# A change to a kernel

A Trainium2 kernel in raw Bass. Each change is traced through the code before it is run; then its result is given, and at the end why.

## The inputs

From the reference program:

~~~python
kernel_name = 'mk_adj_preln_d1_adj_256_a331c0'
_drawn_inputs = setup_inputs
def setup_inputs(seed: int = 0):
    np.random.seed(seed)
    _w = jnp.asarray
    def _rec_inputs():
        import jax
        import jax.numpy as jnp
        _gk = jax.random.key(seed)
        x = -0.0005146 + 1 * jax.random.normal(jax.random.fold_in(_gk, 1), (8, 2048, 256), jnp.float32)
        _w = (1.0 + jnp.arange(2048, dtype=jnp.float32)) ** -0.5
        _w = _w / _w.mean()
        _pij = jnp.clip(0.00195312 * _w[:, None] * _w[None, :], 0.0, 1.0)
        _a = jax.random.uniform(jax.random.fold_in(_gk, 2), (8, 2048, 2048)) < _pij
        adj = _a.astype(jnp.int32)
        return x, adj
    x, adj = _rec_inputs()
    def _L0_gnn_setup():
        import jax, jax.numpy as jnp
        import numpy as np
        B, N, C, OUT, S = (4, 2048, 256, 256, 25)
        DENSITY = 0.008
        key = jax.random.key(seed)
        kA, kX, kW = jax.random.split(key, 3)
        A = jax.random.bernoulli(kA, DENSITY, (B, N, N)).astype(jnp.int32)
        X = jax.random.normal(kX, (B, N, C), dtype=jnp.float32)
        W = jax.random.normal(kW, (2 * C, OUT), dtype=jnp.float32) * np.float32(1.0 / np.sqrt(2 * C))
        b = jnp.zeros((OUT,), dtype=jnp.float32)
        return {'A': A, 'X': X, 'W': W, 'b': b}
    _L0_gnn_all = _L0_gnn_setup()
    _L0_gnn_in = {k: v for k, v in _L0_gnn_all.items() if k in ('W', 'b', )}
    del _L0_gnn_all
    return {
        "x": x,
        "adj": adj,
        "L0_gnn_W": _L0_gnn_in["W"],
        "L0_gnn_b": _L0_gnn_in["b"],
    }
def setup_inputs(seed=0):
    import zlib
    import numpy as np
    out = dict(_drawn_inputs(seed))
    spreads = {'L0_gnn_b': (0.0, 0.1)}
    factors = {}
    for name, (base, spread) in spreads.items():
        noise = np.random.default_rng([zlib.crc32(name.encode()), seed]).standard_normal(out[name].shape)
        drawn = base * np.exp(spread * noise) if base else spread * noise
        out[name] = jnp.asarray(drawn.astype(out[name].dtype))
    for name, factor in factors.items():
        out[name] = (out[name] * factor).astype(out[name].dtype)
    return out
~~~

## The kernel

This version passes the check below. Parts that the changes do not touch are left out, as marked.

~~~python
from contextlib import ExitStack
import concourse.bass as bass
from concourse import mybir
ALU = mybir.AluOpType
ACT = mybir.ActivationFunctionType
F32 = mybir.dt.float32
BF16 = mybir.dt.bfloat16
I32 = mybir.dt.int32
U32 = mybir.dt.uint32
I16 = mybir.dt.int16
U16 = mybir.dt.uint16
I8 = mybir.dt.int8
U8 = mybir.dt.uint8
AX_X = mybir.AxisListType.X
P = 128
S = 25
LIGHT = 8
GROUP = 16
QT = 4
RING_A, RING_B = 8, 2
SINGLE = 8
RING_ADJ, RING_AGG = 3, 3
SKIP = 1 << 20
CREDIT = 32
EPS = 1e-5
def value(batch, per_batch, more):
    return batch * per_batch + more
def due(level):
    return not isinstance(level, int) or level > 0
def user_before(n, ring, per_batch):
# ... lines 31 to 40 left out
def build(nc, x, adj, w, b, out):
    B, N, C = x.shape
    OUT = w.shape[1]
    NT = N // P
    NQ = NT // QT
    NG = N // GROUP
    WORDS = N // 32
    KC = 2 * C // P
    NV = S + 1
    NSLOT = S - 1
    NGRP = (NSLOT - SINGLE) // 4
    COLS = 2 * LIGHT + 2
    HG = 32
    assert NT == 16 and NG == P and C == OUT == 256 and KC == 4
    x_rows = x.rearrange("b (t p) c -> b p t c", p=P)
    out_rows = out.rearrange("b (t p) c -> b p t c", p=P)
    adj_rows = adj.rearrange("b (t p) j -> b t p j", p=P)
    h_dram = [nc.dram_tensor(f"h_table{i}", [N, C], F32).ap() for i in range(2)]
    agg_dram = [nc.dram_tensor(f"agg_table{i}", [N, C], F32).ap() for i in range(2)]
    bits_dram = nc.dram_tensor("bits_table", [N, WORDS], U32).ap()
# ... lines 61 to 63 left out
    with ExitStack() as ctx:
        def sb(name, shape, dt):
            return ctx.enter_context(nc.sbuf_tensor(name, shape, dt))
        def ps(name, shape):
            return ctx.enter_context(nc.psum_tensor(name, shape, F32))
        def sem(name):
            return ctx.enter_context(nc.semaphore(name))
        ident = sb("ident", [P, P], F32)
        before = sb("before", [P, P], BF16)
# ... lines 73 to 87 left out
        tile_no = sb("tile_no", [P, NT], F32)
        xs = sb("xs", [P, 2, NT, C], F32)
        adj_in = sb("adj_in", [P, RING_ADJ, N], I32)
        signs = sb("signs", [P, 2, QT, N], I8)
        work_a = sb("work_a", [P, QT * N // 8], U32)
        work_b = sb("work_b", [P, QT * N // 8], U32)
# ... lines 94 to 146 left out
        const_dve = sem("const_dve")
        x_landed = [sem(f"x_landed{i}") for i in range(NQ)]
        adj_landed = [sem(f"adj_landed{i}") for i in range(RING_ADJ)]
        signed = sem("signed")
        pack_step = sem("pack_step")
        signs_used = sem("signs_used")
        bits_packed = sem("bits_packed")
        bits_stored = sem("bits_stored")
# ... lines 155 to 169 left out
        idx_ready = sem("idx_ready")
        bufs_zeroed = sem("bufs_zeroed")
        agg_zeroed = sem("agg_zeroed")
        gathered_first = sem("gathered_first")
        gathered = [sem(f"gathered{i}") for i in range(RING_A)]
        slot_maxed = sem("slot_maxed")
        group_step = sem("group_step")
        rest_maxed = sem("rest_maxed")
        scattered = [sem(f"scattered{i}") for i in range(NQ)]
        agg_landed = [sem(f"agg_landed{i}") for i in range(NQ)]
        h_ready = sem("h_ready")
        turned = sem("turned")
        joined = sem("joined")
        y_ready = sem("y_ready")
        y_copied = sem("y_copied")
        y_added = sem("y_added")
        out_stored = [sem(f"out_stored{i}") for i in range(NQ)]
        passed_pool, passed_dve, passed_act, passed_pe = [sem(f"passed_{e}") for e in ("pool", "dve", "act", "pe")]
        block = ctx.enter_context(nc.Block())
        @block.sync
        def _(sp):
            sp.dma_start(w_sb[:, :, :], w.rearrange("(k p) n -> p k n", p=P)).then_inc(const_landed, 16)
            sp.dma_start(b_sb[:, :], b.rearrange("(a n) -> a n", a=1)).then_inc(const_landed, 16)
            def load_x(nb, par):
                for q in range(NQ):
                    if due(level := value(nb, 16, -16)):
                        sp.wait_ge(out_stored[q], level)
                    sp.dma_start(xs[:, par, q * QT:(q + 1) * QT, :],
                                 x_rows[nb, :, q * QT:(q + 1) * QT, :]).then_inc(x_landed[q], 16)
            def load_adj(nb, t0, t1):
                for t in range(t0, t1):
                    if due(level := value(nb, NT, user_before(t, RING_ADJ, NT) + 1)):
                        sp.wait_ge(signed, level)
                    sp.dma_start(adj_in[:, t % RING_ADJ, :], adj_rows[nb, t]).then_inc(adj_landed[t % RING_ADJ], 16)
            def iteration(i, par, with_next=True):
                load_adj(i + 1, 8, NT)
                if with_next:
                    load_adj(i + 2, 0, RING_ADJ)
                load_x(i + 1, 1 - par)
                if with_next:
                    load_adj(i + 2, RING_ADJ, 8)
            load_adj(0, 0, 8)
            iteration(-1, 1)
            iteration(0, 0)
            with sp.Fori(0, B // 2 - 2) as pair:
                iteration(pair * 2 + 1, 1)
                iteration(pair * 2 + 2, 0)
            iteration(B - 3, 1)
            iteration(B - 2, 0, with_next=False)
            sp.wait_ge(bits_stored, B * 16)
            for s in out_stored:
                sp.wait_ge(s, B * 16)
            for s in h_stored:
                sp.wait_ge(s, B * 16 * NQ)
            for s in scattered:
                sp.wait_ge(s, B * 16 * QT)
        @block.gpsimd
        def _(pool):
            g = nc.gpsimd
            g.iota(iota_i[:, :], pattern=[[1, P]], base=0, channel_multiplier=0).then_inc(const_pool, 1)
            g.iota(position[:, :], pattern=[[1, N]], base=0, channel_multiplier=0).then_inc(const_pool, 1)
            g.iota(row_in_tile[:, :], pattern=[[0, 1]], base=0, channel_multiplier=1,
                   allow_small_or_imprecise_dtypes=True).then_inc(const_pool, 1)
            g.memset(ident[:, :], 0.0).then_inc(const_pool, 1)
            g.memset(before[:, :], 0.0).then_inc(const_pool, 1)
            pool.wait_ge(const_pool, 5)
            g.affine_select(out=ident[:, :], in_=ident[:, :], compare_op=ALU.not_equal, fill=1.0, base=0,
# ... lines 237 to 239 left out
            def gather(dst, par, column, s):
                pool.indirect_dma_start(dst, None, h_dram[par], bass.IndirectOffsetOnAxis(ap=column, axis=0),
                                        bounds_check=N - 1, oob_is_err=False).then_inc(s, 16)
            def past_two(n, one):
# ... lines 244 to 258 left out
            def heavy(i, par):
# ... lines 260 to 264 left out
                with pool.If(n > 0):
                    for t in range(NT):
                        with pool.If(n > t // 2):
                            pool.indirect_dma_start(
                                heavy_bits[:, t, :], None, bits_dram,
                                bass.IndirectOffsetOnAxis(ap=perm[:, par, t:t + 1], axis=0),
                                bounds_check=N - 1, oob_is_err=False).then_inc(heavy_landed, 16)
                    pool.sem_inc(passed_pool, 1)
            def scatter(b_, par):
# ... lines 274 to 277 left out
                for t in range(NT):
                    pool.indirect_dma_start(
                        agg_dram[par], bass.IndirectOffsetOnAxis(ap=perm[:, par, t:t + 1], axis=0),
                        agg[:, t, :], None, bounds_check=N - 1, oob_is_err=False,
                    ).then_inc(scattered[t // QT], 16)
            def first_slot(i, par):
                n = pool.value_load(n_tiles[0:1, par, S - 1:S], min_val=0, max_val=NT)
                def one(t):
                    if t % QT == 0:
                        pool.wait_ge(agg_zeroed, value(i, NQ, t // QT + 1))
                        pool.sem_inc(passed_pool, 1)
                    gather(agg[:, t, :], par, idx[:, par, 0, t:t + 1], gathered_first)
# ... lines 290 to 296 left out
            def one_slot(i, par, k):
# ... lines 298 to 302 left out
                with pool.If(n > 0):
# ... lines 304 to 311 left out
                    pool.sem_inc(passed_pool, 1)
            def four_slots(i, par, g):
                k0 = SINGLE + 1 + 4 * g
                n = pool.value_load(n_tiles[0:1, par, S - 1 - k0:S - k0], min_val=0, max_val=NT)
                def four(t):
                    for k in range(k0, k0 + 4):
                        gather(buf_a[:, (k - 1) % RING_A, t, :], par, idx[:, par, k, t:t + 1],
                               gathered[(k - 1) % RING_A])
                with pool.If(n > 0):
                    pool.wait_ge(slot_maxed, value(i, NSLOT, k0 + 3 - RING_A))
                    pool.sem_inc(passed_pool, 1)
                    four(0)
                    with pool.If(n > 1):
                        four(1)
                    with pool.If(n > 2):
                        for k in range(k0, k0 + 4):
                            if k - RING_B < k0:
                                pool.wait_ge(slot_maxed, value(i, NSLOT, min(k - RING_B, k0 - 1)))
                            else:
                                pool.wait_ge(rest_maxed, pool.snap(rest_done, min_val=0, max_val=60000) + (k - RING_B - k0 + 1))
                            pool.sem_inc(passed_pool, 1)
                            past_two(n, lambda t: gather(buf_b[:, k % RING_B, t - 2, :], par, idx[:, par, k, t:t + 1],
                                                         gathered[(k - 1) % RING_A]))
                        pool.reg_add(rest_done, rest_done, 4)
                    pool.sem_inc(passed_pool, 1)
            def slots(i, par):
                pool.wait_ge(idx_ready, value(i, 1, 1))
                pool.sem_inc(passed_pool, 1)
                for s in h_stored:
                    pool.wait_ge(s, value(i, 16 * NQ, 16 * NQ))
                    pool.sem_inc(passed_pool, 1)
                first_slot(i, par)
# ... lines 344 to 347 left out
                for g4 in range(NGRP):
                    four_slots(i, par, g4)
            def iteration(i, par, with_next=True):
                slots(i, par)
                if with_next:
                    heavy(i + 1, 1 - par)
                scatter(i, par)
            rest_done = pool.alloc_register("rest_done")
            pool.reg_mov(rest_done, 0)
            heavy(0, 0)
            iteration(0, 0)
            with pool.Fori(0, B // 2 - 1) as pair:
                iteration(pair * 2 + 1, 1)
                iteration(pair * 2 + 2, 0)
            iteration(B - 1, 1, with_next=False)
        @block.scalar
        def _(act):
            a = nc.scalar
            act.wait_ge(const_dve, 10)
            act.wait_ge(const_landed, 32)
            def zero_bufs(i):
                if due(level := value(i, NSLOT, 0)):
                    act.wait_ge(slot_maxed, level)
                    act.sem_inc(passed_act, 1)
                zb = zeros[:, :].unsqueeze(1)
                a.activation(buf_a[:, :, :, :].rearrange("p r t c -> p (r t) c"),
                             zb.to_broadcast([P, RING_A * 2, C]), ACT.Copy)
                a.activation(buf_b[:, :, :, :].rearrange("p r t c -> p (r t) c"),
                             zb.to_broadcast([P, RING_B * (NT - 2), C]), ACT.Copy).then_inc(bufs_zeroed, 1)
            def zero_agg(i):
                for q in range(NQ):
                    if due(level := value(i, 16 * QT, 0)):
                        act.wait_ge(scattered[q], level)
                    a.activation(agg[:, q * QT:(q + 1) * QT, :],
                                 zeros[:, :].unsqueeze(1).to_broadcast([P, QT, C]),
                                 ACT.Copy).then_inc(agg_zeroed, 1)
            def sign_quad(nb, q):
                if due(level := value(nb, NQ, q - 1)):
                    act.wait_ge(signs_used, level)
                for t in range(q * QT, (q + 1) * QT):
                    act.wait_ge(adj_landed[t % RING_ADJ],
                                value(nb, 16 * len(range(t % RING_ADJ, NT, RING_ADJ)), 16 * (t // RING_ADJ) + 16))
                    a.activation(
                        signs[:, q % 2, t % QT, :].rearrange("p (w j e) -> p w e j", j=8, e=4),
                        adj_in[:, t % RING_ADJ, :].rearrange("p (w e j) -> p w e j", e=4, j=8),
                        ACT.Sign).then_inc(signed, 1)
            def store_bits(nb):
                act.wait_ge(bits_packed, value(nb, NQ, NQ))
                act.sem_inc(passed_act, 1)
                if due(level := value(nb, 1, 0)):
                    act.wait_ge(idx_ready, level)
                    act.sem_inc(passed_act, 1)
                act.dma_start(bits_rows, bits[:, :, :]).then_inc(bits_stored, 16)
            def norm(nb, par, half):
                t0, t1 = half * NT // 2, (half + 1) * NT // 2
                act.wait_ge(stats_ready, value(nb, 2, half + 1))
                a.activation(std[:, t0:t1], mean_var[:, t0:t1, 1], ACT.Sqrt, bias=eps[:, :]).then_inc(std_ready, 1)
                if due(level := value(nb, NSLOT, -NSLOT)):
                    act.wait_ge(slot_maxed, level)
                    act.sem_inc(passed_act, 1)
                act.wait_ge(norm_ready, value(nb, 2, half + 1))
                act.sem_inc(passed_act, 1)
                for pair_t in range(t0 // 2, t1 // 2):
                    if due(level := value(nb, 16 * NQ, 16 * (pair_t // 2))):
                        act.wait_ge(h_stored[pair_t % 2], level)
                        act.sem_inc(passed_act, 1)
                    for t in range(2 * pair_t, 2 * pair_t + 2):
                        a.activation(h_out[:, pair_t % 2, t % 2, :], xs[:, par, t, :], ACT.Relu,
                                     bias=shift[:, par, t:t + 1], scale=rstd[:, par, t:t + 1]).then_inc(h_written, 1)
                    act.wait_ge(h_written, value(nb, NT, 2 * pair_t + 2))
                    act.sem_inc(passed_act, 1)
                    act.dma_start(h_rows[par][:, 2 * pair_t:2 * pair_t + 2, :],
                                  h_out[:, pair_t % 2, :, :]).then_inc(h_stored[pair_t % 2], 16)
            def load_agg(b_, par, q):
                if q == 0:
                    for s in scattered:
                        act.wait_ge(s, value(b_, 16 * QT, 16 * QT))
                        act.sem_inc(passed_act, 1)
                act.wait_ge(y_added, value(b_, NQ, user_before(q, RING_AGG, NQ) + 1 + CREDIT))
                act.sem_inc(passed_act, 1)
                act.dma_start(agg_in[:, q % RING_AGG, :, :], agg_rows[par][:, q * QT:(q + 1) * QT, :]).then_inc(agg_landed[q], 16)
            def h_again(b_, par, t):
                act.wait_ge(turned, value(b_, NT, t - 1 + CREDIT))
                a.activation(h_tile[:, t % 2, :], xs[:, par, t, :], ACT.Relu, bias=shift[:, par, t:t + 1],
                             scale=rstd[:, par, t:t + 1]).then_inc(h_ready, 1)
            def join(b_, t):
                act.wait_ge(y_ready, value(b_, NT, t - 1 + CREDIT))
                act.wait_ge(turned, value(b_, NT, t + 1 + CREDIT))
                act.sem_inc(passed_act, 1)
                a.activation(joined_t[:, t % 2, :], turned_ps[t % 2][:, :], ACT.Copy).then_inc(joined, 1)
            def relu_y(b_, t):
                act.wait_ge(y_ready, value(b_, NT, t + 1 + CREDIT))
                a.activation(agg_in[:, t // QT % RING_AGG, t % QT, :], y_ps[t % 2][:, :], ACT.Relu).then_inc(y_copied, 1)
            def store_out(b_, par, q):
                act.wait_ge(y_added, value(b_, NQ, q + 1 + CREDIT))
                act.sem_inc(passed_act, 1)
                act.dma_start(out_rows[b_, :, q * QT:(q + 1) * QT, :],
                              xs[:, par, q * QT:(q + 1) * QT, :]).then_inc(out_stored[q], 16)
            def quad_c(b_, par, q):
                if 0 < q < NQ - 1:
                    load_agg(b_, par, q + 1)
                h_again(b_, par, q * QT)
                for t in range(q * QT, (q + 1) * QT):
                    if t + 1 < (q + 1) * QT:
                        h_again(b_, par, t + 1)
                    join(b_, t)
                    if t > q * QT:
                        relu_y(b_, t - 1)
                relu_y(b_, t)
            def iteration(i, par, with_a=True, with_next=True, with_b=True, with_c=True):
                other = 1 - par
                if with_b:
                    zero_agg(i)
                if with_c:
                    load_agg(i - 1, other, 0)
                    load_agg(i - 1, other, 1)
                if with_b:
                    zero_bufs(i)
                if with_c:
                    quad_c(i - 1, other, 0)
                if with_a:
                    sign_quad(i + 1, 2)
                if with_c:
                    quad_c(i - 1, other, 1)
                    store_out(i - 1, other, 0)
                if with_a:
                    sign_quad(i + 1, 3)
                if with_c:
                    quad_c(i - 1, other, 2)
                    store_out(i - 1, other, 1)
                    quad_c(i - 1, other, 3)
                    store_out(i - 1, other, 2)
                if with_a:
                    norm(i + 1, other, 0)
                if with_c:
                    store_out(i - 1, other, 3)
                if with_a:
                    norm(i + 1, other, 1)
                    store_bits(i + 1)
                    if with_next:
                        sign_quad(i + 2, 0)
                        sign_quad(i + 2, 1)
            act.sem_inc(joined, CREDIT)
            act.sem_inc(y_copied, CREDIT)
            sign_quad(0, 0)
            sign_quad(0, 1)
            iteration(-1, 1, with_b=False, with_c=False)
            iteration(0, 0, with_c=False)
            with act.Fori(0, B // 2 - 2) as pair:
                iteration(pair * 2 + 1, 1)
                iteration(pair * 2 + 2, 0)
            iteration(B - 3, 1)
            iteration(B - 2, 0, with_next=False)
            iteration(B - 1, 1, with_a=False)
            iteration(B, 0, with_a=False, with_b=False)
        @block.tensor
        def _(pe):
            pe.wait_ge(const_pool, 7)
            pe.wait_ge(const_dve, 10)
            pe.wait_ge(const_landed, 32)
            def turn(b_, t):
                pe.wait_ge(joined, value(b_, NT, t - 1 + CREDIT))
                pe.wait_ge(h_ready, value(b_, NT, t + 1))
                pe.sem_inc(passed_pe, 1)
                if t % QT == 0:
                    pe.wait_ge(agg_landed[t // QT], value(b_, 16, 16))
                    pe.sem_inc(passed_pe, 1)
                for c in range(KC):
                    src = h_tile[:, t % 2, c * P:(c + 1) * P] if c < 2 else agg_in[:, t // QT % RING_AGG, t % QT, (c - 2) * P:(c - 1) * P]
# ... lines 517 to 527 left out
            def products(b_):
                for q in range(NQ):
                    for t in range(q * QT, (q + 1) * QT):
                        turn(b_, t)
                        if t % QT:
                            multiply(b_, t - 1)
                    multiply(b_, t)
            def rank_rows(nb):
                pe.wait_ge(onehot_ready, value(nb, 1, 1))
                flat = onehot[:, :, :].rearrange("p v t -> p (v t)")
                nc.tensor.matmul(before_ps[:, :], before[:, :], flat, start=True, stop=True)
                nc.tensor.matmul(total_ps[:, :], ones_bf[:, :], flat, start=True, stop=True).then_inc(hist_ready, 1)
                for s in range(NT):
                    pe.wait_ge(select_ready, value(nb, NT, s + 1))
                    for d in range(NT):
                        last = nc.tensor.matmul(
                            ranked_ps[:, d * COLS:(d + 1) * COLS], select[:, s % 2, d * P:(d + 1) * P],
                            carried[:, s, :], start=(s == 0 and d == 0), stop=(s == NT - 1), skip_group_check=True)
                    last.then_inc(carried_step, 1)
            pe.sem_inc(turned, CREDIT)
            pe.sem_inc(y_ready, CREDIT)
            rank_rows(0)
            rank_rows(1)
            with pe.Fori(0, B // 2 - 1) as pair:
                products(pair * 2)
                rank_rows(pair * 2 + 2)
                products(pair * 2 + 1)
                rank_rows(pair * 2 + 3)
            products(B - 2)
            products(B - 1)
        @block.vector
        def _(dve):
# ... lines 560 to 592 left out
            PACK = 7
            def pack_quad(nb, q):
                def step(n):
                    return value(nb, PACK * NQ, PACK * q + n)
                s = signs[:, q % 2, :, :].rearrange("p t n -> p (t n)").bitcast(U32)
                dve.wait_ge(signed, value(nb, NT, (q + 1) * QT))
                v.tensor_scalar(s, s, 0x01010101, None, ALU.bitwise_and).then_inc(pack_step, 1)
                if due(level := value(nb, NQ, q)):
                    dve.wait_ge(found_ready, level)
                    dve.sem_inc(passed_dve, 1)
                dve.wait_ge(pack_step, step(1))
                two = s.rearrange("p (n two) -> p n two", two=2)
                v.scalar_tensor_tensor(half1, two[:, :, 1], 1, two[:, :, 0], ALU.logical_shift_left,
                                       ALU.bitwise_or).then_inc(pack_step, 1)
                dve.wait_ge(pack_step, step(2))
                dve.sem_inc(passed_dve, 1)
                dve.sem_inc(signs_used, 1)
                two = half1.rearrange("p (n two) -> p n two", two=2)
                v.scalar_tensor_tensor(half2, two[:, :, 1], 2, two[:, :, 0], ALU.logical_shift_left,
                                       ALU.bitwise_or).then_inc(pack_step, 1)
                if q == 0:
                    if due(level := value(nb, 16, 0)):
                        dve.wait_ge(bits_stored, level)
                dve.wait_ge(pack_step, step(3))
                dve.sem_inc(passed_dve, 1)
                two = half2.rearrange("p (n two) -> p n two", two=2)
                quad = bits[:, q * QT:(q + 1) * QT, :]
                v.scalar_tensor_tensor(quad.rearrange("p t w -> p (t w)"), two[:, :, 1], 4, two[:, :, 0],
                                       ALU.logical_shift_left, ALU.bitwise_or).then_inc(pack_step, 1)
                dve.wait_ge(pack_step, step(4))
                dve.sem_inc(passed_dve, 1)
                dve.sem_inc(bits_packed, 1)
                v.scalar_tensor_tensor(keys[:, :, :], quad.bitcast(U16), 128.0,
                                       group_no[:, :].unsqueeze(1).to_broadcast([P, QT, NG]),
                                       ALU.mult, ALU.add).then_inc(pack_step, 1)
                dve.wait_ge(pack_step, step(5))
                dve.sem_inc(passed_dve, 1)
                for t in range(QT):
                    ins = v.max(top_groups[:, t, :], keys[:, t, :])
                ins.then_inc(pack_step, 1)
                dve.wait_ge(pack_step, step(6))
                v.tensor_tensor(cand[:, :, :, :].rearrange("p t g i -> p (t g) i"),
                                top_groups[:, :, :].rearrange("p t g -> p (t g)").unsqueeze(2).to_broadcast([P, QT * 8, GROUP]),
                                pick[:, :].unsqueeze(1).to_broadcast([P, QT * 8, GROUP]),
                                ALU.bitwise_and).then_inc(pack_step, 1)
                dve.wait_ge(pack_step, step(7))
                dve.sem_inc(passed_dve, 1)
                for t in range(QT):
                    ins = v.max(found[:, q * QT + t, :], cand[:, t, :, :].rearrange("p g i -> p (g i)"))
                ins.then_inc(found_ready, 1)
            NORM = 6
            def norm_stats(nb, par, half):
                t0, t1 = half * NT // 2, (half + 1) * NT // 2
                for q in range(2 * half, 2 * half + 2):
                    dve.wait_ge(x_landed[q], value(nb, 16, 16))
                    dve.sem_inc(passed_dve, 1)
                for t in range(t0, t1):
                    ins = v.bn_stats(stats[:, t, :], xs[:, par, t, :])
                ins.then_inc(norm_step, 1)
                if due(level := value(nb, 2, half - 1)):
                    dve.wait_ge(std_ready, level)
                    dve.sem_inc(passed_dve, 1)
                dve.wait_ge(norm_step, value(nb, NORM, 3 * half + 1))
                dve.sem_inc(passed_dve, 1)
                for t in range(t0, t1):
                    ins = v.bn_aggr(mean_var[:, t, :], stats[:, t, :])
                ins.then_inc(stats_ready, 1)
            def norm_scale(nb, par, half):
                t0, t1 = half * NT // 2, (half + 1) * NT // 2
                if due(level := value(nb, NT, -NT)):
                    dve.wait_ge(h_ready, level)
                    dve.sem_inc(passed_dve, 1)
                dve.wait_ge(std_ready, value(nb, 2, half + 1))
                v.reciprocal(rstd[:, par, t0:t1], std[:, t0:t1]).then_inc(norm_step, 1)
                dve.wait_ge(norm_step, value(nb, NORM, 3 * half + 2))
                v.scalar_tensor_tensor(shift[:, par, t0:t1], mean_var[:, t0:t1, 0], -1.0, rstd[:, par, t0:t1], ALU.mult,
                                       ALU.mult).then_inc(norm_step, 1)
                dve.wait_ge(norm_step, value(nb, NORM, 3 * half + 3))
                dve.sem_inc(norm_ready, 1)
            RANK = 34
            def count_rows(nb, steps):
                f2 = found[:, :, :].rearrange("p t k -> p (t k)")
                dve.wait_ge(found_ready, value(nb, NQ, NQ))
                dve.sem_inc(passed_dve, 1)
                v.tensor_copy(found_f[:, :], f2).then_inc(found_step, steps.up())
                dve.wait_ge(found_step, steps.now)
                dve.sem_inc(passed_dve, 1)
                v.tensor_scalar(found_f[:, :].bitcast(I32), found_f[:, :].bitcast(I32), 23, None,
                                     ALU.logical_shift_right).then_inc(found_step, steps.up())
                v.tensor_scalar(f2, f2, 127, None, ALU.bitwise_and).then_inc(found_step, steps.up())
                dve.wait_ge(found_step, steps.now)
                dve.sem_inc(passed_dve, 1)
                if due(level := value(nb, NT, 0)):
                    dve.wait_ge(carried_step, level)
                v.tensor_copy(carried[:, :, 0:LIGHT], found[:, :, :]).then_inc(found_step, steps.up())
# ... lines 688 to 700 left out
                dve.sem_inc(passed_dve, 1)
                v.tensor_scalar(pb, pb, 0x3333, None, ALU.bitwise_and).then_inc(found_step, steps.up())
                dve.wait_ge(found_step, steps.now)
                dve.sem_inc(passed_dve, 1)
# ... lines 705 to 707 left out
                v.tensor_scalar(pb, pa, 4, 0x0F0F, ALU.logical_shift_right, ALU.bitwise_and).then_inc(found_step, steps.up())
                v.tensor_scalar(pa, pa, 0x0F0F, None, ALU.bitwise_and).then_inc(found_step, steps.up())
                dve.wait_ge(found_step, steps.now)
                dve.sem_inc(passed_dve, 1)
# ... lines 712 to 726 left out
                dve.sem_inc(passed_dve, 1)
                v.tensor_scalar(count[:, :], count[:, :], float(S), None, ALU.min).then_inc(found_step, steps.up())
                dve.wait_ge(found_step, steps.now)
                dve.sem_inc(passed_dve, 1)
                if due(level := value(nb, 1, 0)):
                    dve.wait_ge(hist_ready, level)
                v.tensor_tensor(onehot[:, :, :], count[:, :].unsqueeze(1).to_broadcast([P, NV, NT]),
                                counts_down[:, :].unsqueeze(2).to_broadcast([P, NV, NT]),
                                ALU.is_equal).then_inc(onehot_ready, 1)
            def rank_rows(nb, steps):
                dve.wait_ge(hist_ready, value(nb, 1, 1))
                v.tensor_tensor_scan(cum[:, :], ones_f[:, :], total_ps[:, :], 0.0, ALU.mult, ALU.add).then_inc(found_step, steps.up())
                dve.wait_ge(found_step, steps.now)
                dve.sem_inc(passed_dve, 1)
                v.tensor_tensor(spot[:, :], cum[:, :], total_ps[:, :], ALU.subtract).then_inc(found_step, steps.up())
                dve.wait_ge(found_step, steps.now)
                dve.sem_inc(passed_dve, 1)
                v.tensor_tensor(spot[:, :], spot[:, :], before_ps[:, :], ALU.add).then_inc(found_step, steps.up())
                dve.wait_ge(found_step, steps.now)
                dve.sem_inc(passed_dve, 1)
                v.tensor_tensor(spot[:, :], spot[:, :], onehot[:, :, :].rearrange("p v t -> p (v t)"), ALU.mult).then_inc(found_step, steps.up())
                dve.wait_ge(found_step, steps.now)
                dve.sem_inc(passed_dve, 1)
                v.tensor_reduce(rank[:, :], spot[:, :].rearrange("p (v t) -> p t v", v=NV), AX_X, ALU.add).then_inc(found_step, steps.up())
                dve.wait_ge(found_step, steps.now)
                dve.sem_inc(passed_dve, 1)
            def select_rows(nb):
                for s in range(NT):
                    if due(level := value(nb, NT, s - 1)):
                        dve.wait_ge(carried_step, level)
                    v.tensor_scalar(select[:, s % 2, :], position[:, :], rank[:, s:s + 1], None,
                                    ALU.is_equal).then_inc(select_ready, 1)
            def index_rows(nb, par, steps):
                for s in scattered:
                    if due(level := value(nb, 16 * QT, -16 * QT)):
                        dve.wait_ge(s, level)
                        dve.sem_inc(passed_dve, 1)
                more_than = cum[:, :].rearrange("p (v t) -> p v t", v=NV)
                v.tensor_scalar(tiles_f[:, 0:S], more_than[:, 0:S, NT - 1], float(P - 1), None,
                                ALU.add).then_inc(found_step, steps.up())
                v.tensor_scalar(tiles_f[:, S:S + 1], more_than[:, S - 1 - LIGHT:S - LIGHT, NT - 1], float(2 * P - 1), None,
                                ALU.add).then_inc(found_step, steps.up())
                dve.wait_ge(found_step, steps.now)
                dve.sem_inc(passed_dve, 1)
                v.tensor_scalar(n_tiles[:, par, 0:S], tiles_f[:, 0:S], 7, None,
                                ALU.logical_shift_right).then_inc(found_step, steps.up())
                v.tensor_scalar(n_tiles[:, par, S:S + 1], tiles_f[:, S:S + 1], 8, None,
                                ALU.logical_shift_right).then_inc(found_step, steps.up())
                dve.wait_ge(carried_step, value(nb, NT, NT))
                v.tensor_copy(ranked[:, :, :].rearrange("p t c -> p (t c)"), ranked_ps[:, :]).then_inc(found_step, steps.up())
                dve.wait_ge(found_step, steps.now)
                dve.sem_inc(passed_dve, 1)
                group, bit1 = ranked[:, :, 0:LIGHT], ranked[:, :, LIGHT:2 * LIGHT]
                so = slot_of[:, :].rearrange("p (t k) -> p t k", k=8)
                no = no_slot[:, :].rearrange("p (t k) -> p t k", k=8)
                v.scalar_tensor_tensor(so, group, float(GROUP), bit1, ALU.mult, ALU.add).then_inc(found_step, steps.up())
                v.tensor_scalar(no, bit1, 0.0, float(SKIP), ALU.is_equal, ALU.mult).then_inc(found_step, steps.up())
                v.scalar_tensor_tensor(row_of[:, :], ranked[:, :, 2 * LIGHT + 1], float(P),
                                            ranked[:, :, 2 * LIGHT], ALU.mult, ALU.add).then_inc(found_step, steps.up())
                dve.wait_ge(found_step, steps.now)
                dve.sem_inc(passed_dve, 1)
                v.scalar_tensor_tensor(idx[:, par, 0:LIGHT, :].rearrange("p k t -> p t k"), so, -1.0, no,
                                            ALU.add, ALU.add).then_inc(found_step, steps.up())
                v.tensor_copy(perm[:, par, :], row_of[:, :]).then_inc(found_step, steps.up())
                dve.wait_ge(found_step, steps.now)
                dve.sem_inc(passed_dve, 1)
                dve.sem_inc(ranked_ready, 1)
                assert steps.n == RANK, steps.n
            HEAVY = 37
# ... lines 796 to 878 left out
            def maxed(lo, hi, k):
                src = buf_a[:, (k - 1) % RING_A, lo:hi, :] if hi <= 2 else buf_b[:, k % RING_B, lo - 2:hi - 2, :]
                dst = agg[:, lo:hi, :]
                return v.tensor_tensor(dst, dst, src, ALU.max)
            def slot(i, par, k):
                n = dve.value_load(n_tiles[0:1, par, S - 1 - k:S - k], min_val=0, max_val=NT)
                if k == 1:
                    n0 = dve.value_load(n_tiles[0:1, par, S - 1:S], min_val=0, max_val=NT)
                    dve.reg_add(total_first, total_first, n0 * 16)
                    dve.wait_ge(agg_zeroed, value(i, NQ, NQ))
                    dve.sem_inc(passed_dve, 1)
                    dve.wait_ge(bufs_zeroed, value(i, 1, 1))
                    dve.sem_inc(passed_dve, 1)
                    with dve.If(n0 > 0):
                        dve.wait_ge(gathered_first, read(total_first))
                        dve.sem_inc(passed_dve, 1)
                total = totals[(k - 1) % RING_A]
                dve.reg_add(total, total, n * 16)
                if due(level := value(i, NSLOT, k - 1)):
                    dve.wait_ge(slot_maxed, level)
                    dve.sem_inc(passed_dve, 1)
                with dve.If(n > 0):
                    dve.wait_ge(gathered[(k - 1) % RING_A], read(total))
                    dve.sem_inc(passed_dve, 1)
                    with dve.If(n > 1):
                        with dve.If(n > 2):
                            with dve.If(n > 4):
                                with dve.If(n > 8):
                                    maxed(8, NT, k)
                                maxed(4, 8, k)
                            maxed(2, 4, k)
                        maxed(1, 2, k)
                    dve.sem_inc(passed_dve, 1)
                maxed(0, 1, k).then_inc(slot_maxed, 1)
            def four_slots(i, par, g4):
                k0 = SINGLE + 1 + 4 * g4
                r = (k0 - 1) % RING_A
                n = dve.value_load(n_tiles[0:1, par, S - 1 - k0:S - k0], min_val=0, max_val=NT)
                dve.wait_ge(slot_maxed, value(i, NSLOT, k0 - 1))
                dve.sem_inc(passed_dve, 1)
                for j in range(4):
                    dve.reg_add(totals[r + j], totals[r + j], n * 16)
                with dve.If(n > 0):
                    with dve.If(n > 2):
                        for j in range(4):
                            dve.wait_ge(gathered[r + j], read(totals[r + j]))
                            dve.sem_inc(passed_dve, 1)
                            with dve.If(n > 4):
                                with dve.If(n > 8):
                                    maxed(8, NT, k0 + j)
                                maxed(4, 8, k0 + j)
                            maxed(2, 4, k0 + j).then_inc(rest_maxed, 1)
                            dve.reg_add(rest_done, rest_done, 1)
                            dve.wait_ge(rest_maxed, read(rest_done))
                            dve.sem_inc(passed_dve, 1)
                    for j in range(4):
                        dve.wait_ge(gathered[r + j], read(totals[r + j]))
                        dve.sem_inc(passed_dve, 1)
                def fold(t):
                    return v.tensor_tensor(buf_a[:, r:r + 2, t, :], buf_a[:, r:r + 2, t, :], buf_a[:, r + 2:r + 4, t, :],
                                           ALU.max)
                with dve.If(n > 1):
                    fold(1)
                fold(0).then_inc(group_step, 1)
                dve.wait_ge(group_step, value(i, 2 * NGRP, 2 * g4 + 1))
                dve.sem_inc(passed_dve, 1)
                with dve.If(n > 1):
                    maxed(1, 2, k0)
                maxed(0, 1, k0).then_inc(group_step, 1)
                dve.wait_ge(group_step, value(i, 2 * NGRP, 2 * g4 + 2))
                dve.sem_inc(passed_dve, 1)
                with dve.If(n > 1):
                    maxed(1, 2, k0 + 1)
                maxed(0, 1, k0 + 1).then_inc(slot_maxed, 4)
            def add_x(b_, par, q):
                dve.wait_ge(y_copied, value(b_, NT, (q + 1) * QT + CREDIT))
                quad = xs[:, par, q * QT:(q + 1) * QT, :]
                v.tensor_tensor(quad, quad, agg_in[:, q % RING_AGG, :, :], ALU.add).then_inc(y_added, 1)
            def iteration(i, par, with_a=True, with_b=True, with_c=True):
                nb, other = i + 1, 1 - par
                steps = Steps(nb * RANK)
                if with_a:
                    pack_quad(nb, 0)
                    pack_quad(nb, 1)
                if with_c:
                    add_x(i - 1, other, 0)
                if with_a:
                    pack_quad(nb, 2)
                if with_b:
                    slot(i, par, 1)
                if with_c:
                    add_x(i - 1, other, 1)
                if with_a:
                    pack_quad(nb, 3)
                if with_b:
                    slot(i, par, 2)
                if with_c:
                    add_x(i - 1, other, 2)
                if with_b:
                    slot(i, par, 3)
                if with_a:
                    norm_stats(nb, other, 0)
                if with_b:
                    slot(i, par, 4)
                if with_a:
                    norm_scale(nb, other, 0)
                if with_c:
                    add_x(i - 1, other, 3)
                if with_b:
                    slot(i, par, 5)
                if with_a:
                    count_rows(nb, steps)
                if with_b:
                    slot(i, par, 6)
                if with_a:
                    norm_stats(nb, other, 1)
                if with_b:
                    slot(i, par, 7)
                if with_a:
                    norm_scale(nb, other, 1)
                if with_b:
                    slot(i, par, 8)
                if with_a:
                    rank_rows(nb, steps)
                if with_b:
                    four_slots(i, par, 0)
                if with_a:
                    select_rows(nb)
                if with_b:
                    four_slots(i, par, 1)
                    four_slots(i, par, 2)
                if with_a:
                    index_rows(nb, other, steps)
                if with_b:
                    four_slots(i, par, 3)
                if with_a:
                    heavy_rows(nb, other)
            iteration(-1, 1, with_b=False, with_c=False)
            iteration(0, 0, with_c=False)
            with dve.Fori(0, B // 2 - 1) as pair:
                iteration(pair * 2 + 1, 1)
                iteration(pair * 2 + 2, 0)
            iteration(B - 1, 1, with_a=False)
            iteration(B, 0, with_a=False, with_b=False)
_INS = ["x", "adj", "L0_gnn_W", "L0_gnn_b"]
def kernel(**inputs):
    import numpy as _np
    import concourse.bacc as _bacc
    from concourse import mybir as _mybir
    from concourse.bass_utils import run_bass_kernel_spmd as _run
    nc = _bacc.Bacc("TRN2", target_bir_lowering=False, num_devices=1)
    arrays, args = {}, []
    for name in _INS:
        a = _np.ascontiguousarray(inputs[name])
        arrays[f"in_{name}_dram"] = a
        args.append(nc.dram_tensor(f"in_{name}_dram", a.shape, _mybir.dt.from_np(a.dtype), kind="ExternalInput").ap())
    shape = tuple(inputs["x"].shape)
    args.append(nc.dram_tensor("out_dram", shape, _mybir.dt.float32, kind="ExternalOutput").ap())
# ... lines 1037 to 1040 left out
~~~

## The check

Each version is built for the chip and then run in the instruction-level simulator with its race detector on. The run must end, and the outputs must be finite and agree with the reference within bounds. A version can fail by a data race, a semaphore race, a deadlock, NaN or inf, wrong values, a read of memory that it has not written, or a refusal by the build. The simulator fills memory that was never written with NaN and refuses most reads of bytes that still belong to an earlier tile.

## Change 1, to the kernel above

~~~diff
--- before.py
+++ after.py
@@ -190,12 +190,11 @@
         def _(sp):
             sp.dma_start(w_sb[:, :, :], w.rearrange("(k p) n -> p k n", p=P)).then_inc(const_landed, 16)
             sp.dma_start(b_sb[:, :], b.rearrange("(a n) -> a n", a=1)).then_inc(const_landed, 16)
-            def load_x(nb, par):
-                for q in range(NQ):
-                    if due(level := value(nb, 16, -16)):
-                        sp.wait_ge(out_stored[q], level)
-                    sp.dma_start(xs[:, par, q * QT:(q + 1) * QT, :],
-                                 x_rows[nb, :, q * QT:(q + 1) * QT, :]).then_inc(x_landed[q], 16)
+            def load_x(nb, par, q):
+                if due(level := value(nb, 16, -16)):
+                    sp.wait_ge(out_stored[q], level)
+                sp.dma_start(xs[:, par, q * QT:(q + 1) * QT, :],
+                             x_rows[nb, :, q * QT:(q + 1) * QT, :]).then_inc(x_landed[q], 16)
             def load_adj(nb, t0, t1):
                 for t in range(t0, t1):
                     if due(level := value(nb, NT, user_before(t, RING_ADJ, NT) + 1)):
@@ -204,10 +203,15 @@
             def iteration(i, par, with_next=True):
                 load_adj(i + 1, 8, NT)
                 if with_next:
-                    load_adj(i + 2, 0, RING_ADJ)
-                load_x(i + 1, 1 - par)
+                    load_adj(i + 2, 0, 3)
+                load_x(i + 1, 1 - par, 0)
                 if with_next:
-                    load_adj(i + 2, RING_ADJ, 8)
+                    load_adj(i + 2, 3, 5)
+                load_x(i + 1, 1 - par, 1)
+                if with_next:
+                    load_adj(i + 2, 5, 8)
+                load_x(i + 1, 1 - par, 2)
+                load_x(i + 1, 1 - par, 3)
             load_adj(0, 0, 8)
             iteration(-1, 1)
             iteration(0, 0)
@@ -381,16 +385,17 @@
                     a.activation(agg[:, q * QT:(q + 1) * QT, :],
                                  zeros[:, :].unsqueeze(1).to_broadcast([P, QT, C]),
                                  ACT.Copy).then_inc(agg_zeroed, 1)
-            def sign_quad(nb, q):
-                if due(level := value(nb, NQ, q - 1)):
-                    act.wait_ge(signs_used, level)
-                for t in range(q * QT, (q + 1) * QT):
-                    act.wait_ge(adj_landed[t % RING_ADJ],
-                                value(nb, 16 * len(range(t % RING_ADJ, NT, RING_ADJ)), 16 * (t // RING_ADJ) + 16))
-                    a.activation(
-                        signs[:, q % 2, t % QT, :].rearrange("p (w j e) -> p w e j", j=8, e=4),
-                        adj_in[:, t % RING_ADJ, :].rearrange("p (w e j) -> p w e j", e=4, j=8),
-                        ACT.Sign).then_inc(signed, 1)
+            def sign_tile(nb, t):
+                if t % QT == 0:
+                    if due(level := value(nb, NQ, t // QT - 1)):
+                        act.wait_ge(signs_used, level)
+                        act.sem_inc(passed_act, 1)
+                act.wait_ge(adj_landed[t % RING_ADJ],
+                            value(nb, 16 * len(range(t % RING_ADJ, NT, RING_ADJ)), 16 * (t // RING_ADJ) + 16))
+                a.activation(
+                    signs[:, t // QT % 2, t % QT, :].rearrange("p (w j e) -> p w e j", j=8, e=4),
+                    adj_in[:, t % RING_ADJ, :].rearrange("p (w e j) -> p w e j", e=4, j=8),
+                    ACT.Sign).then_inc(signed, 1)
             def store_bits(nb):
                 act.wait_ge(bits_packed, value(nb, NQ, NQ))
                 act.sem_inc(passed_act, 1)
@@ -443,7 +448,7 @@
                 act.sem_inc(passed_act, 1)
                 act.dma_start(out_rows[b_, :, q * QT:(q + 1) * QT, :],
                               xs[:, par, q * QT:(q + 1) * QT, :]).then_inc(out_stored[q], 16)
-            def quad_c(b_, par, q):
+            def quad_c(b_, par, q, sign_of=None, sign_t=0, signs_a_tile=0):
                 if 0 < q < NQ - 1:
                     load_agg(b_, par, q + 1)
                 h_again(b_, par, q * QT)
@@ -451,46 +456,44 @@
                     if t + 1 < (q + 1) * QT:
                         h_again(b_, par, t + 1)
                     join(b_, t)
+                    for n in range(signs_a_tile):
+                        sign_tile(sign_of, sign_t + t % QT * signs_a_tile + n)
                     if t > q * QT:
                         relu_y(b_, t - 1)
                 relu_y(b_, t)
             def iteration(i, par, with_a=True, with_next=True, with_b=True, with_c=True):
                 other = 1 - par
+                with_next = with_a and with_next
                 if with_b:
+                    zero_bufs(i)
                     zero_agg(i)
                 if with_c:
                     load_agg(i - 1, other, 0)
                     load_agg(i - 1, other, 1)
-                if with_b:
-                    zero_bufs(i)
-                if with_c:
-                    quad_c(i - 1, other, 0)
-                if with_a:
-                    sign_quad(i + 1, 2)
-                if with_c:
+                    quad_c(i - 1, other, 0, i + 1, 8, 2 * with_a)
                     quad_c(i - 1, other, 1)
                     store_out(i - 1, other, 0)
-                if with_a:
-                    sign_quad(i + 1, 3)
-                if with_c:
-                    quad_c(i - 1, other, 2)
+                    quad_c(i - 1, other, 2, i + 2, 0, 1 * with_next)
                     store_out(i - 1, other, 1)
-                    quad_c(i - 1, other, 3)
+                    quad_c(i - 1, other, 3, i + 2, 4, 1 * with_next)
                     store_out(i - 1, other, 2)
+                elif with_a:
+                    for t in range(8, NT):
+                        sign_tile(i + 1, t)
                 if with_a:
                     norm(i + 1, other, 0)
+                    store_bits(i + 1)
                 if with_c:
                     store_out(i - 1, other, 3)
                 if with_a:
                     norm(i + 1, other, 1)
-                    store_bits(i + 1)
-                    if with_next:
-                        sign_quad(i + 2, 0)
-                        sign_quad(i + 2, 1)
+                if not with_c and with_next:
+                    for t in range(8):
+                        sign_tile(i + 2, t)
             act.sem_inc(joined, CREDIT)
             act.sem_inc(y_copied, CREDIT)
-            sign_quad(0, 0)
-            sign_quad(0, 1)
+            for t in range(8):
+                sign_tile(0, t)
             iteration(-1, 1, with_b=False, with_c=False)
             iteration(0, 0, with_c=False)
             with act.Fori(0, B // 2 - 2) as pair:
@@ -750,8 +753,8 @@
                 v.tensor_reduce(rank[:, :], spot[:, :].rearrange("p (v t) -> p t v", v=NV), AX_X, ALU.add).then_inc(found_step, steps.up())
                 dve.wait_ge(found_step, steps.now)
                 dve.sem_inc(passed_dve, 1)
-            def select_rows(nb):
-                for s in range(NT):
+            def select_rows(nb, s0, s1):
+                for s in range(s0, s1):
                     if due(level := value(nb, NT, s - 1)):
                         dve.wait_ge(carried_step, level)
                     v.tensor_scalar(select[:, s % 2, :], position[:, :], rank[:, s:s + 1], None,
@@ -960,56 +963,54 @@
                 if with_a:
                     pack_quad(nb, 0)
                     pack_quad(nb, 1)
-                if with_c:
-                    add_x(i - 1, other, 0)
-                if with_a:
                     pack_quad(nb, 2)
+                    pack_quad(nb, 3)
                 if with_b:
                     slot(i, par, 1)
                 if with_c:
-                    add_x(i - 1, other, 1)
-                if with_a:
-                    pack_quad(nb, 3)
+                    add_x(i - 1, other, 0)
                 if with_b:
                     slot(i, par, 2)
                 if with_c:
-                    add_x(i - 1, other, 2)
+                    add_x(i - 1, other, 1)
+                if with_a:
+                    count_rows(nb, steps)
                 if with_b:
                     slot(i, par, 3)
+                if with_c:
+                    add_x(i - 1, other, 2)
+                if with_a:
+                    rank_rows(nb, steps)
+                if with_b:
+                    slot(i, par, 4)
                 if with_a:
                     norm_stats(nb, other, 0)
                 if with_b:
-                    slot(i, par, 4)
-                if with_a:
-                    norm_scale(nb, other, 0)
+                    slot(i, par, 5)
                 if with_c:
                     add_x(i - 1, other, 3)
-                if with_b:
-                    slot(i, par, 5)
-                if with_a:
-                    count_rows(nb, steps)
+                if with_a:
+                    select_rows(nb, 0, NT // 2)
                 if with_b:
                     slot(i, par, 6)
                 if with_a:
+                    norm_scale(nb, other, 0)
+                    select_rows(nb, NT // 2, NT)
+                if with_b:
+                    slot(i, par, 7)
+                if with_a:
+                    index_rows(nb, other, steps)
+                if with_b:
+                    slot(i, par, 8)
+                    four_slots(i, par, 0)
+                if with_a:
                     norm_stats(nb, other, 1)
                 if with_b:
-                    slot(i, par, 7)
+                    four_slots(i, par, 1)
                 if with_a:
                     norm_scale(nb, other, 1)
                 if with_b:
-                    slot(i, par, 8)
-                if with_a:
-                    rank_rows(nb, steps)
-                if with_b:
-                    four_slots(i, par, 0)
-                if with_a:
-                    select_rows(nb)
-                if with_b:
-                    four_slots(i, par, 1)
                     four_slots(i, par, 2)
-                if with_a:
-                    index_rows(nb, other, steps)
-                if with_b:
                     four_slots(i, par, 3)
                 if with_a:
                     heavy_rows(nb, other)
~~~

### Trace

1. The hunks in order.
 - SP `load_x` takes one quad `q`. Touches `xs`, `x_landed[q]`, `out_stored[q]`.
 - SP `iteration` interleaves: adj(i+1) 8..15, adj(i+2) 0..2, x quad 0, adj 3..4, x quad 1, adj 5..7, x quads 2 and 3. Touches `adj_in` slots t % 3, `signed`, `adj_landed`.
 - ACT `sign_quad` becomes `sign_tile(nb, t)`, with the `signs_used` wait at t % 4 == 0 and a new `sem_inc(passed_act, 1)`. Touches `signs`.
 - `quad_c` gains `sign_of, sign_t, signs_a_tile` and calls `sign_tile` after `join`.
 - ACT `iteration`: `zero_bufs` goes before `zero_agg`; signing moves into `quad_c`, with an `elif with_a` path; `store_bits` moves between the norm halves; `if not with_c and with_next` signs 8 tiles of i+2 at the end.
 - ACT prologue signs tiles 0..7 of batch 0.
 - DVE `select_rows` takes a range s0..s1.
 - DVE `iteration` reorders packs, slots, `add_x`, count, rank, norm, select and index.

2. Steady state, ACT signing inside `quad_c`, taking i = 1. `quad_c(0, other, 0, 2, 8, 2)` signs 8 + t%4*2 + n, which is 8,9 / 10,11 / 12,13 / 14,15 of batch 2. Tile 8 waits `signs_used` >= 2*4+1 = 9, given by `pack_quad(2, 0)`; tile 12 waits for 10, given by `pack_quad(2, 1)`. DVE runs both packs first in its iteration. Their `signed` waits are 36 and 40, covered by tiles 0..7 of batch 2, which ACT signs in its iteration 0. Can the packs of quads 2 and 3, now ahead of `slot(i, par, 1)`, block ACT? ACT reaches `quad_c(.., 0)` after `zero_bufs(1)` (`slot_maxed` >= 24, all from DVE iteration 0), `zero_agg(1)` (scatter of batch 0), and two `load_agg` calls that need only `y_added` of older batches. None needs `slot(1, .., 1)`. No cycle shows here.

3. Steady state, SP against ACT at i = 1. adj(3) tiles 0..2 need `signed` up to tile 15 of batch 2, done in quad 0. x(2) quad 0 waits `out_stored[0]` >= 16, and `store_out(0, other, 0)` precedes `quad_c(.., 2)`. Tiles 3 and 4 of batch 3 need tiles 0 and 1 signed, which happens in `quad_c(.., 2)`. x quad 1 waits `out_stored[1]`, stored before `quad_c(.., 3)`, where tiles 4..7 are signed. The last x quads follow tile 7, whose ring predecessor is tile 4. All of this comes before `norm(2, ..)` in ACT, so it closes because the signing of i+2 precedes the norms.

4. The path with `with_c` false has the opposite order: signing of i+2 comes after both norms. Does SP still deliver x in time? Run the prologue, i = -1.
 SP: `load_adj(0, 0, 8)`, then `iteration(-1, 1)`: `load_adj(0, 8, 16)`, then `load_adj(1, 0, 3)`. Those last three write slots 0, 1, 2, last used by tiles 15, 13, 14 of batch 0, so `signed` up to 16 suffices. `load_x(0, 0, 0)`: level 16*0-16 is not due, and the DMA is issued to `x_landed[0]`. Next is `load_adj(1, 3, 5)`. Tile 3 goes to slot 0, where tile 0 of batch 1 lies. The wait is `value(1, 16, user_before(3, 3, 16) + 1)`. The body of `user_before` is omitted, but the previous user of slot 3 % 3 = 0 is tile 0, so the level is 16 + 0 + 1 = 17. A smaller value would let tile 3 overwrite unsigned tile 0, and the ring relies on this wait.

5. Who raises `signed` to 17? ACT: `for t in range(8): sign_tile(0, t)` gives 8. `iteration(-1, 1, with_b=False, with_c=False)` takes `elif with_a` and signs 8..15 of batch 0: `signed` = 16. Do their waits pass? Tile 8 needs `signs_used` >= 1 and tile 12 needs 2, both from DVE packs of quads 0 and 1. Then comes `norm(0, 0, 0)`: `act.wait_ge(stats_ready, value(0, 2, 1))`, level 1. The loop that signs batch 1 tile 0, `for t in range(8): sign_tile(i + 2, t)`, stands after `norm(i + 1, other, 1)`. So `signed` stays 16 until ACT passes both norms.

6. Who raises `stats_ready` to 1? Only `norm_stats(0, 0, 0)` on DVE. DVE `iteration(-1, ..)`: four packs (last `signed` level 16, met), `count_rows`, `rank_rows(0)` with PE's `hist_ready`, then `norm_stats`: `for q in range(0, 2): dve.wait_ge(x_landed[q], value(0, 16, 16))`. Level 16 on `x_landed[0]` is met; `x_landed[1]` needs `load_x(0, 0, 1)`. That call is on the SP queue after `load_adj(1, 3, 5)`, and SP is held at `signed` >= 17. No other engine increments `x_landed[1]`, and SP's later loads of quad 1 stand behind this one.

7. The ring is therefore SP (`signed` >= 17) -> ACT (`stats_ready` >= 1) -> DVE (`x_landed[1]` >= 16) -> SP. Could `CREDIT` break it? The printed credits go to `joined`, `y_copied`, `turned` and `y_ready`; some DVE lines are omitted, but a credit on `signed`, `x_landed` or `stats_ready` would break their exact levels (pack would read unsigned tiles). In the former order SP issued all four x quads after adj tile 2 and before adj tile 3, so `x_landed[1]` never depended on batch 1's signing. The moved x loads removed that.

8. Remaining places, briefly. `store_bits(0)` and the swap of `zero_bufs` and `zero_agg` come after the stall or keep their own waits (`slot_maxed`, `scattered`). `select_rows` in halves covers s = 0..7 and 8..15 with the same per-s `carried_step` wait. In DVE, `rank_rows` precedes both select halves and `index_rows` follows them, so the `steps` order is unchanged. `norm_scale(.., 0)` waits `h_ready` for batches up to i-1, issued in `quad_c` before ACT's norm. Parts of `count_rows` and `heavy_rows` are omitted and not judged.

9. Does anything fail before the stall? Up to that point the work is constants, packs of batch 0, counting, ranking and the first adj and x loads. Each has its printed wait: `adj_landed` before Sign, `signed` before pack, `signs_used` before reuse. No printed new access there is unordered. The cycle depends on no timing: every schedule reaches `signed` = 16 and stops. The forecast is a hang in the prologue, with SP, ACT and DVE waiting on one another.

Verdict before the run: it deadlocks (chance of passing: 3 in 100).

### Result

The version deadlocked.

~~~text
DeadlockException: Deadlock detected!
simulate(): machine quiescent with 41 timeline(s) still parked — deadlock:
  core 0 I-13264: parked on SemWait { wait: SyncWait { sync_type: semaphore, id: 123, ant_name: Some("stats_ready"), wait_mode: sem_ge_imm, wait_value: Some(1), wait_reg: None }, receive_overhead_ns: 8 }
  core 0 I-15243: parked on SemWait { wait: SyncWait { sync_type: semaphore, id: 119, ant_name: Some("select_ready"), wait_mode: sem_ge_imm, wait_value: Some(1), wait_reg: None }, receive_overhead_ns: 29 }
~~~

## Trying a fix

Step 7 found this ring. The message's `stats_ready` at 1 is ACT's norm wait; `select_ready` at 1 is PE's, whose feeder DVE stands before `select_rows`. A repair must raise `signed` to 17 before ACT's first norm, which keeps the interleaved x loads.

~~~diff
--- before.py
+++ after.py
@@ -481,4 +481,7 @@
                     for t in range(8, NT):
                         sign_tile(i + 1, t)
+                    if with_next:
+                        for t in range(8):
+                            sign_tile(i + 2, t)
                 if with_a:
                     norm(i + 1, other, 0)
@@ -488,7 +491,4 @@
                 if with_a:
                     norm(i + 1, other, 1)
-                if not with_c and with_next:
-                    for t in range(8):
-                        sign_tile(i + 2, t)
             act.sem_inc(joined, CREDIT)
             act.sem_inc(y_copied, CREDIT)
~~~

Batch 1's tiles 0 and 4 now wait for `signs_used` 3 and 4, which the packs of batch 0 give before `norm_stats`. SP then passes 17 and issues x quad 1. Iteration 0 closes the same way for batch 2, and `signed` counts stay in order. The remaining risk is a race or hang in the reordered DVE work, first reached now, or in left-out lines such as `heavy_rows`; the printed waits show none. Chance of passing: 80 in 100.

The patched version passed the check.

The run confirms that signing the next batch before the norms ends the ring; it was not run on a chip. The same path serves `iteration(0, 0)`. Two levels are short: "must raise `signed` to 17" and "SP then passes 17 and issues x quad 1" leave out tile 4, which needs 18; x quads 2 and 3 stand behind tile 7, at 21. Nor is "must" exact: reordering SP's prologue loads would also do. The patch cures the fault and keeps the change's steady state; in the two iterations without `with_c`, ACT's norms now stand behind eight more signs. No run tested the other hunks alone.

## Why change 1 failed

The deciding rule is from the code: each queue blocks at its wait, and nobody else raises these semaphores. Before the change, SP's order protected the prologue: no x load stood behind a wait on the next batch's signing, so ACT could norm first. The ring needs no particular timing, so a chip would hang as well (not run); the Trainium skill's page Debugging Trainium Hangs lists unsatisfiable semaphore waits as a cause of hangs.

The trace in hindsight. The forecast was right, and by the real cause. Steps 4 to 7 decided it.

Step 3 is false in "All of this comes before `norm(2, ..)` in ACT". The load of x quad 3 waits for `out_stored[3]` >= 16, and `store_out(i - 1, other, 3)` stands after `norm(i + 1, other, 0)` and `store_bits(i + 1)`. It makes no cycle, because the first norm half needs only quads 0 and 1, and `store_bits(i + 1)` waits for no x load of that batch. Step 2 is also inexact in "need only `y_added` of older batches": `load_agg` with q == 0 first waits for all the `scattered` semaphores at `value(0, 64, 64)` = 64. `zero_agg(1)` has already waited for the same level, so this adds no cycle.

Step 4 infers the omitted body of `user_before`. Step 7 partly rests on omitted DVE lines about credits. The result agrees with both. The patched version passed, so the check found no second fault behind the ring.

To carry over. When loads on one queue are interleaved so that a ring-slot wait precedes another load, run the prologue paths separately from the steady state. Check that the engine freeing the slot does not first need, directly or through another engine, the load queued behind that wait.
